# A change to a kernel

A Trainium2 kernel in raw Bass. Each change is traced through the code before it is run; then its result is given, and at the end why.

## The kernel

This version passes the check below.

~~~python
from contextlib import ExitStack
import concourse.bass as bass
from concourse import mybir
from concourse.alu_op_type import AluOpType as ALU
F32 = mybir.dt.float32
F32R = mybir.dt.float32r
I32 = mybir.dt.int32
ACT = mybir.ActivationFunctionType
P = 128
TILES = 4
HALVES = 2
ROWS = 8
RING = 8
COVER = {"cols": 1.0, "zt": 1.0, "h1": 0.25, "h2": 0.25, "y": 0.25}
COVER_STAGE = 2.5
LEAD = 7
SLOTS = 32
QUAD = 4
BANK = 512
HOT = 5
def build(nc, dense_t, ids, hot_ids, tables, hot_tables, w1, b1, w2, b2, w3, out):
    nf = len(tables)
    nh = len(hot_tables)
    feats = nf + nh + 1
    batch = dense_t.shape[1]
    n_super = TILES * P
    n_half = n_super // HALVES
    tiles_half = TILES // HALVES
    supers = batch // n_super
    groups = P // QUAD
    assert n_super // QUAD == P and batch % n_super == 0 and 2 * n_half == BANK
    pairs = feats * (feats - 1) // 2
    kz = 117
    n_kz = pairs // kz
    assert kz * n_kz == pairs
    d1, d2 = w1.shape[1], w2.shape[1]
    m1, m2 = d1 // P, d2 // P
    hot_rows = hot_tables[0].shape[0]
    kh = hot_rows // ROWS
    assert kh <= P and all(t.shape[0] == hot_rows for t in hot_tables)
    turn_groups = [list(range(f, min(f + 4, nf))) for f in range(0, nf, 4)]
    n_turn = len(turn_groups)
    fills_half = nh + tiles_half * n_turn
    per_fill = BANK // (QUAD * feats)
    n_gram = groups // per_fill
    assert n_gram * per_fill == groups
    gram_half = tiles_half * n_gram
    groups_half = tiles_half * groups
    pair_start = [q * feats - q * (q + 1) // 2 for q in range(feats)]
    col_groups = [list(range(q, min(q + 4, feats - 1))) for q in range(0, feats - 1, 4)]
    n_cols = len(col_groups)
    tail = ([("cols", g) for g in range(n_cols)] + [("zt", k) for k in range(n_kz)]
            + [("h1", m) for m in range(m1)] + [("h2", m) for m in range(m2)] + [("y", 0)])
    tail_count = {kind: len([1 for key in tail if key[0] == kind]) for kind in ("cols", "zt", "h1", "h2", "y")}
    tail_bank = {key: j % 2 for j, key in enumerate(tail)}
    tail_nth = {key: j // 2 for j, key in enumerate(tail)}
    tail_per = [len([j for j in range(len(tail)) if j % 2 == b]) for b in range(2)]
    parts = {"cols": 1, "zt": 1, "h1": n_kz + 1, "h2": m1, "y": 1}
    tail_steps = [("tail", key, part) for key in tail for part in range(parts[key[0]])]
    items = HALVES * nh
    chunks = items * ROWS
    assert items % 2 == 0 and nh >= 5
    def chunk_steps(at):
        step = [("chunk", at)]
        if (at + LEAD - 1) % (2 * ROWS) == 0:
            step.append(("ids", (at + LEAD) // (2 * ROWS)))
        return step
    early = 2 * ROWS
    first_steps = [("ids", 0)] + [step for at in range(early) for step in chunk_steps(at)]
    def plan(first, last):
        steps = []
        for half in range(HALVES):
            tail_half = [] if first and half == 0 else [(*step, half) for step in tail_steps]
            turns = [[("turn", half * tiles_half + k, g) for g in range(n_turn)] for k in range(tiles_half)]
            n = nh * ROWS - early
            tail_at = [0.0]
            for _, key, part, *_ in tail_half:
                ends = part == parts[key[0]] - 1 and key[1] == tail_count[key[0]] - 1
                tail_at.append(tail_at[-1] + (COVER_STAGE if ends else COVER[key[0]]))
            scale = 1.1 * n / tail_at[-1] if tail_half else 0
            turn_at = [(i * (n // ROWS) // n_turn + 1) * ROWS - 1 for i in range(n_turn)]
            for i in range(n):
                steps += [step for step, at in zip(tail_half, tail_at) if i - 1 < at * scale <= i]
                steps += chunk_steps(half * nh * ROWS + early + i)
                steps += [turn for turn, at in zip(turns[0], turn_at) if at == i]
            steps += [step for step, at in zip(tail_half, tail_at) if at * scale > n - 1]
            assert len([s for s in steps if s[0] == "tail" and s[3] == half]) == len(tail_half)
            m = half * gram_half
            for i in range(n_gram):
                steps += turns[1][i * n_turn // n_gram:(i + 1) * n_turn // n_gram]
                steps.append(("gram", m + i))
            m += n_gram
            at = (half + 1) * nh * ROWS
            for i in range(n_gram):
                steps.append(("gram", m + i))
                if half == 0 or not last:
                    for c in range(i * early // n_gram, (i + 1) * early // n_gram):
                        steps += chunk_steps(at + c)
            steps.append(("xt free",))
        return [step for step in steps if not last or step != ("ids", items // 2)]
    fill_steps = [("hot", s[1] // ROWS) if s[0] == "chunk" else s for s in first_steps + plan(True, True)
                  if s[0] == "turn" or (s[0] == "chunk" and s[1] % ROWS == 0)]
    fill_no = {step: n for n, step in enumerate(fill_steps)}
    fills = len(fill_steps)
    assert fills == HALVES * fills_half
    with ExitStack() as ctx:
        def sb(name, shape, dt=F32):
            return ctx.enter_context(nc.sbuf_tensor(name, shape, dt))
        def psum(name, shape):
            return ctx.enter_context(nc.psum_tensor(name, shape, F32))
        def sem(name):
            return ctx.enter_context(nc.semaphore(name))
        ident = sb("ident", [P, P])
        ids_sb = [sb(f"ids_sb{k}", [P, nf], I32) for k in range(TILES)]
        raw = [sb(f"raw{k}", [P, nf, P]) for k in range(TILES)]
        xt = sb("xt", [P, n_half, SLOTS])
        dense_sb = sb("dense_sb", [P, batch])
        hot_hi = sb("hot_hi", [P, nh, ROWS, P], F32R)
        hot_lo = sb("hot_lo", [P, nh, ROWS, P], F32R)
        ids_row = sb("ids_row", [nh, batch], F32R)
        pick = sb("pick", [nh, nh, P], F32R)
        row_no = sb("row_no", [P, ROWS])
        onehot = sb("onehot", [P, RING, n_half], F32R)
        gram = sb("gram", [P, groups_half, feats])
        z = sb("z", [P, QUAD, pairs])
        zt_hi = sb("zt_hi", [P, n_kz, n_half], F32R)
        zt_lo = sb("zt_lo", [P, n_kz, n_half], F32R)
        h1 = sb("h1", [P, m1, n_half])
        h1_hi = sb("h1_hi", [P, m1, n_half], F32R)
        h1_lo = sb("h1_lo", [P, m1, n_half], F32R)
        h2 = sb("h2", [P, m2, n_half])
        w1z_hi = sb("w1z_hi", [P, n_kz, d1], F32R)
        w1z_lo = sb("w1z_lo", [P, n_kz, d1], F32R)
        w1d_sb = sb("w1d_sb", [P, d1])
        w2_hi = sb("w2_hi", [P, m1, d2], F32R)
        w2_lo = sb("w2_lo", [P, m1, d2], F32R)
        w3_sb = sb("w3_sb", [P, m2])
        b1_sb = sb("b1_sb", [P, m1])
        b2_sb = sb("b2_sb", [P, m2])
        hot_in = [buf[0:kh, n * ROWS:(n + 1) * ROWS, :].rearrange("p a b -> p (a b)")
                  for buf, count in ((raw[3], 2), (raw[2], 2), (raw[1], 2)) for n in range(count)]
        assert len(hot_in) >= nh
        ids_row_in = xt[0:nh, :, :].rearrange("j b f -> j (b f)")[:, 0:batch].bitcast(I32)
        w1z_in = gram[:, :, :].rearrange("p g q -> p (g q)")[0:kz, 0:n_kz * d1]
        w2_in = z[:, :, :].rearrange("p s c -> p (s c)")[:, 0:m1 * d2]
        pick_in = z[0:nh, :, :].rearrange("j s c -> j (s c)")[:, 0:nh * P]
        x_ps = [psum(f"x_ps{b}", [P, BANK]) for b in range(3)]
        ids_ps = psum("ids_ps", [P, 2, n_half])
        gram_ps = [psum(f"gram_ps{b}", [P, BANK]) for b in range(2)]
        tail_ps = [psum(f"tail_ps{b}", [P, BANK]) for b in range(2)]
        slots_opened = sem("slots_opened")
        slot_ids_opened = sem("slot_ids_opened")
        ids_opened = sem("ids_opened")
        stages_opened = sem("stages_opened")
        ids_in = [sem(f"ids_in{k}") for k in range(TILES)]
        rows_in = [[sem(f"rows_in{k}_{g}") for g in range(n_turn)] for k in range(TILES)]
        hot_landed = [sem(f"hot_landed{j}") for j in range(nh)]
        ids_row_landed = sem("ids_row_landed")
        dense_in = sem("dense_in")
        weights_in = sem("weights_in")
        weights_rounded = sem("weights_rounded")
        weights_split = sem("weights_split")
        zt_rounded = sem("zt_rounded")
        h1_rounded = sem("h1_rounded")
        h1_split = sem("h1_split")
        ident_ready = sem("ident_ready")
        consts_ready = sem("consts_ready")
        hot_rounded = sem("hot_rounded")
        hot_split = sem("hot_split")
        ids_row_ready = sem("ids_row_ready")
        xt_cleared = sem("xt_cleared")
        ids_full = sem("ids_full")
        chunk_ready = sem("chunk_ready")
        chunk_used = sem("chunk_used")
        turn_full = [sem(f"turn_full{k}") for k in range(TILES)]
        x_copied = sem("x_copied")
        dense_copied = sem("dense_copied")
        gram_full = sem("gram_full")
        gram_act = sem("gram_act")
        gram_dve = sem("gram_dve")
        tail_full = {kind: sem(f"{kind}_full") for kind in tail_count}
        tail_copied = [sem(f"tail_copied{b}") for b in range(2)]
        y_stored = sem("y_stored")
        block = ctx.enter_context(nc.Block())
        def reach(eng, which, value):
            if not isinstance(value, int) or value > 0:
                eng.wait_ge(which, value)
        def gram_copy(eng, copy, done, quads, T, m):
            eng.wait_ge(gram_full, T * (HALVES * gram_half) + (m + 1))
            if m % gram_half == 0:
                reach(eng, tail_full["cols"], T * (HALVES * n_cols) + m // gram_half * n_cols)
            for s in quads:
                rows = slice(32 * s, 32 * s + 32)
                src = gram_ps[m % 2][rows, 0:per_fill * QUAD * feats].rearrange(
                    "p (g c) -> p g c", g=per_fill)[:, :, s * feats:(s + 1) * feats]
                last = copy(gram[rows, per_fill * (m % gram_half):per_fill * (m % gram_half + 1), :], src)
            last.then_inc(done, 1)
        def counted(T, half, per_half, more):
            return T * (HALVES * per_half) + ((half - 1) * per_half + more)
        def tail_copy(eng, copy, T, half, key):
            kind, j = key
            bank = tail_bank[key]
            ps = tail_ps[bank]
            eng.wait_ge(tail_full[kind], counted(T, half, tail_count[kind], j + 1))
            if kind == "cols":
                for c, q in enumerate(col_groups[j]):
                    src = ps[0:groups_half, c * P:(c + 1) * P].rearrange("g (s p) -> g s p", s=QUAD)[:, :, q + 1:feats]
                    last = copy(z[0:groups_half, :, pair_start[q]:pair_start[q] + feats - 1 - q], src)
            elif kind == "zt":
                src = ps[0:kz, 0:n_half].rearrange("p (s g) -> p g s", s=QUAD)
                nc.scalar.copy(zt_hi[0:kz, j, :].rearrange("p (g s) -> p g s", s=QUAD), src).then_inc(zt_rounded, 1)
                return
            elif kind == "h1":
                first = nc.scalar.activation(h1[:, j, :], ps[:, 0:n_half], ACT.Relu, bias=b1_sb[:, j:j + 1])
                first.then_inc(tail_copied[bank], 1)
                eng.wait_ge(tail_copied[bank], counted(T, half, tail_per[bank], tail_nth[key] + 1))
                nc.scalar.copy(h1_hi[:, j, :], h1[:, j, :]).then_inc(h1_rounded, 1)
                return
            elif kind == "h2":
                last = nc.scalar.activation(h2[:, j, :], ps[:, 0:n_half], ACT.Relu, bias=b2_sb[:, j:j + 1])
            else:
                last = nc.scalar.copy(dense_sb[0:1, bass.ds(counted(T, half, n_half, 0), n_half)], ps[0:1, 0:n_half])
            last.then_inc(tail_copied[bank], 1)
        def last_by_vector(key):
            return key[0] == "cols" and tail_bank[key] == 1
        def tail_split(dve, T, half, key):
            kind, j = key
            bank = tail_bank[key]
            if kind == "zt":
                dve.wait_ge(zt_rounded, counted(T, half, n_kz, j + 1))
                src = tail_ps[bank][0:kz, 0:n_half].rearrange("p (s g) -> p g s", s=QUAD)
                hi, lo = (part[0:kz, j, :].rearrange("p (g s) -> p g s", s=QUAD) for part in (zt_hi, zt_lo))
                nc.vector.tensor_tensor(lo, src, hi.bitcast(F32), ALU.subtract).then_inc(tail_copied[bank], 1)
            elif kind == "h1":
                dve.wait_ge(h1_rounded, counted(T, half, m1, j + 1))
                nc.vector.tensor_tensor(h1_lo[:, j, :], h1[:, j, :], h1_hi[:, j, :].bitcast(F32),
                                        ALU.subtract).then_inc(h1_split, 1)
        @block.sync
        def _(sp):
            for k in range(TILES):
                sp.dma_start(ids_sb[k][:, :], ids[:, k, :]).then_inc(ids_in[k], 16)
            sp.dma_start(ids_row_in, hot_ids).then_inc(ids_row_landed, 16)
            for j in range(nh):
                sp.dma_start(hot_in[j], hot_tables[j].rearrange("(p c) d -> p (c d)", c=ROWS)).then_inc(
                    hot_landed[j], 16)
            sp.dma_start(dense_sb[:, :], dense_t).then_inc(dense_in, 16)
            sp.dma_start(w1z_in.rearrange("p (k n) -> p k n", k=n_kz),
                         w1[0:pairs, :].rearrange("(k p) n -> p k n", p=kz)).then_inc(weights_in, 16)
            sp.dma_start(w1d_sb[:, :], w1[pairs:pairs + P, :]).then_inc(weights_in, 16)
            sp.dma_start(w3_sb[:, :], w3).then_inc(weights_in, 16)
            sp.dma_start(b1_sb[:, :], b1).then_inc(weights_in, 16)
            sp.dma_start(b2_sb[:, :], b2).then_inc(weights_in, 16)
            sp.wait_ge(ids_row_ready, 2)
            sp.dma_start(w2_in.rearrange("p (k n) -> p k n", k=m1),
                         w2.rearrange("(k p) n -> p k n", p=P)).then_inc(weights_in, 16)
            with sp.Fori(1, supers) as T:
                for k in range(TILES):
                    sp.wait_ge(turn_full[k], T * n_turn)
                    sp.sem_inc(slot_ids_opened, 1)
                    sp.dma_start(ids_sb[k][:, :], ids[:, bass.ds(T * TILES + k, 1), :].rearrange(
                        "p o f -> p (o f)")).then_inc(ids_in[k], 16)
        @block.gpsimd
        def _(pool):
            nc.gpsimd.memset(ident[:, :], 0.0).then_inc(consts_ready, 1)
            nc.gpsimd.memset(pick_in, 0.0).then_inc(consts_ready, 1)
            pool.wait_ge(consts_ready, 2)
            nc.gpsimd.affine_select(out=ident[:, :], in_=ident[:, :], compare_op=ALU.not_equal, fill=1.0, base=0,
                                    pattern=[[-1, P]], channel_multiplier=1).then_inc(ident_ready, 1)
            pick3 = pick_in.rearrange("j (k p) -> j k p", k=nh)
            nc.gpsimd.affine_select(out=pick3, in_=pick3, compare_op=ALU.not_equal, fill=1.0, base=0,
                                    pattern=[[-1, nh], [0, P]], channel_multiplier=1).then_inc(consts_ready, 1)
            nc.gpsimd.iota(row_no[:, :], pattern=[[1, ROWS]], base=0, channel_multiplier=ROWS,
                           allow_small_or_imprecise_dtypes=True).then_inc(consts_ready, 1)
            def gathers(T):
                for k in range(TILES):
                    pool.wait_ge(ids_in[k], (T + 1) * 16)
                    reach(pool, turn_full[k], T * n_turn)
                    if isinstance(T, int) and k > 0:
                        pool.wait_ge(hot_split, nh)
                    pool.sem_inc(slots_opened, 1)
                    for g, fs in enumerate(turn_groups):
                        for f in fs:
                            nc.gpsimd.indirect_dma_start(
                                out=raw[k][:, f, :], out_offset=None, in_=tables[f],
                                in_offset=bass.IndirectOffsetOnAxis(ap=ids_sb[k][:, f:f + 1], axis=0),
                            ).then_inc(rows_in[k][g], 16)
            gathers(0)
            with pool.Fori(1, supers) as T:
                gathers(T)
        @block.tensor
        def _(pe):
            def x_free(T, n):
                reach(pe, x_copied, T * fills + (n - (len(x_ps) - 1) if n > 0 else 0))
                return x_ps[n % len(x_ps)]
            def turn_rows(T, k, g):
                pe.wait_ge(rows_in[k][g], (T + 1) * (16 * len(turn_groups[g])))
                ps = x_free(T, fill_no["turn", k, g])
                for c, f in enumerate(turn_groups[g]):
                    last = nc.tensor.transpose(ps[:, c * P:(c + 1) * P], raw[k][:, f, :], ident[:, :])
                last.then_inc(turn_full[k], 1)
            def hot_ids_spread(T, pair):
                reach(pe, chunk_ready, T * chunks + pair * 2 * ROWS)
                pe.sem_inc(ids_opened, 1)
                for i in range(2):
                    half, j = divmod(2 * pair + i, nh)
                    last = nc.tensor.matmul(ids_ps[:, i, :], pick[:, j, :],
                                            ids_row[:, bass.ds(T * n_super + half * n_half, n_half)],
                                            start=True, stop=True)
                last.then_inc(ids_full, 1)
            def hot_chunk(T, at):
                item, c = divmod(at, ROWS)
                half, j = divmod(item, nh)
                n = fill_no["hot", item]
                ps = (x_free(T, n) if c == 0 else x_ps[n % len(x_ps)])[:, 0:n_half]
                if isinstance(T, int) and T == 0 and half == 0 and c == 0:
                    pe.wait_ge(hot_split, j + 1)
                pe.wait_ge(chunk_ready, T * chunks + (at + 1))
                for table in (hot_hi, hot_lo):
                    last = nc.tensor.matmul(ps, table[0:kh, j, c, :], onehot[0:kh, at % RING, :],
                                            start=(c == 0 and table is hot_hi), stop=(c == ROWS - 1 and table is hot_lo))
                last.then_inc(chunk_used, 1)
            def products(T, m):
                for done in (gram_act, gram_dve):
                    reach(pe, done, T * (HALVES * gram_half) + (m - 1))
                for g in range(per_fill):
                    b = ((m % gram_half) * per_fill + g) * QUAD
                    col = g * QUAD * feats
                    last = nc.tensor.matmul(gram_ps[m % 2][:, col:col + QUAD * feats],
                                            xt[:, b:b + QUAD, :].rearrange("p b f -> p (b f)"),
                                            xt[:, b:b + QUAD, 0:feats], start=True, stop=True)
                last.then_inc(gram_full, 1)
            def tail_has(kind, T, half):
                for b in range(2):
                    nth = [tail_nth[key] for key in tail if key[0] == kind and tail_bank[key] == b]
                    if nth:
                        pe.wait_ge(tail_copied[b], counted(T, half, tail_per[b], max(nth) + 1))
            def tail_step(T, key, part, half):
                kind, j = key
                bank = tail_bank[key]
                ps = tail_ps[bank]
                if part == 0:
                    if j == 0:
                        if kind == "cols":
                            for done in (gram_act, gram_dve):
                                pe.wait_ge(done, counted(T, half, gram_half, gram_half))
                        elif kind == "h2":
                            pe.wait_ge(h1_split, counted(T, half, m1, m1))
                        else:
                            tail_has({"zt": "cols", "h1": "zt", "y": "h2"}[kind], T, half)
                    reach(pe, tail_copied[bank], counted(T, half, tail_per[bank], tail_nth[key]))
                    if kind in ("cols", "zt"):
                        pe.sem_inc(stages_opened, 1)
                if kind == "cols":
                    for c, q in enumerate(col_groups[j]):
                        last = nc.tensor.transpose(ps[0:groups_half, c * P:(c + 1) * P], gram[:, :, q], ident[:, :])
                elif kind == "zt":
                    for s in range(QUAD):
                        last = nc.tensor.transpose(ps[0:kz, s * groups_half:(s + 1) * groups_half],
                                                   z[0:groups_half, s, j * kz:(j + 1) * kz],
                                                   ident[0:groups_half, 0:groups_half])
                elif kind == "h1":
                    w = slice(j * P, (j + 1) * P)
                    if part == 0:
                        last = nc.tensor.matmul(ps[:, 0:n_half], w1d_sb[:, w],
                                                dense_sb[:, bass.ds(counted(T, half, n_half, 0), n_half)],
                                                start=True, stop=False)
                    else:
                        k = part - 1
                        for n, (a, b) in enumerate(((w1z_hi, zt_hi), (w1z_hi, zt_lo), (w1z_lo, zt_hi))):
                            last = nc.tensor.matmul(ps[:, 0:n_half], a[0:kz, k, w], b[0:kz, k, :],
                                                    start=False, stop=(part == n_kz and n == 2))
                elif kind == "h2":
                    for n, (a, b) in enumerate(((w2_hi, h1_hi), (w2_hi, h1_lo), (w2_lo, h1_hi))):
                        last = nc.tensor.matmul(ps[:, 0:n_half], a[:, part, j * P:(j + 1) * P], b[:, part, :],
                                                start=(part == 0 and n == 0), stop=(part == m1 - 1 and n == 2))
                else:
                    for c in range(m2):
                        last = nc.tensor.matmul(ps[0:1, 0:n_half], w3_sb[:, c:c + 1], h2[:, c, :],
                                                start=(c == 0), stop=(c == m2 - 1))
                if part == parts[kind] - 1:
                    last.then_inc(tail_full[kind], 1)
            def walk(T, steps):
                for kind, *what in steps:
                    if kind == "ids":
                        hot_ids_spread(T + what[0] // (items // 2), what[0] % (items // 2))
                    elif kind == "chunk":
                        hot_chunk(T + what[0] // chunks, what[0] % chunks)
                    elif kind == "turn":
                        turn_rows(T, *what)
                    elif kind == "tail":
                        tail_step(T, *what)
                    elif kind == "gram":
                        half, first = divmod(what[0], gram_half)
                        if first % n_gram == 0:
                            k = half * tiles_half + first // n_gram
                            pe.wait_ge(x_copied, T * fills + (fill_no["turn", k, n_turn - 1] + 1))
                            pe.wait_ge(dense_copied, T * HALVES + (half + 1))
                        products(T, *what)
            pe.wait_ge(ident_ready, 1)
            pe.wait_ge(ids_row_ready, 2)
            walk(0, first_steps)
            pe.wait_ge(weights_in, 6 * 16)
            pe.wait_ge(weights_split, 2)
            pe.wait_ge(dense_in, 16)
            walk(0, plan(True, False))
            with pe.Fori(1, supers - 1) as T:
                walk(T, plan(False, False))
            walk(supers - 1, plan(False, True))
            for _, key, part in tail_steps:
                tail_step(supers, key, part, 0)
        @block.scalar
        def _(act):
            copy = nc.scalar.copy
            def hot_copy(T, at):
                T, at = T + at // chunks, at % chunks
                half, j = divmod(at // ROWS, nh)
                act.wait_ge(chunk_used, T * chunks + (at + 1))
                copy(xt[:, :, nf + j], x_ps[fill_no["hot", at // ROWS] % len(x_ps)][:, 0:n_half]).then_inc(x_copied, 1)
                if j == 0:
                    copy(xt[:, :, nf + nh], dense_sb[:, bass.ds(T * n_super + half * n_half, n_half)]
                         ).then_inc(dense_copied, 1)
            def walk(T, steps):
                waiting, grams = [], 0
                for kind, *what in steps:
                    if kind == "chunk":
                        at = what[0]
                        if at % ROWS == ROWS - 1:
                            if at // ROWS % nh < early // ROWS and at >= early:
                                waiting.append(at)
                            else:
                                hot_copy(T, at)
                    elif kind == "xt free":
                        for m, at in enumerate(waiting):
                            if m == 0:
                                act.wait_ge(gram_full, T * (HALVES * gram_half) + grams)
                            hot_copy(T, at)
                        waiting = []
                    elif kind == "turn":
                        k, g = what
                        fs = turn_groups[g]
                        act.wait_ge(turn_full[k], T * n_turn + (g + 1))
                        n = fill_no["turn", k, g]
                        b = (k % tiles_half) * P
                        src = x_ps[n % len(x_ps)][:, 0:len(fs) * P].rearrange("p (f b) -> p b f", b=P)
                        copy(xt[:, b:b + P, fs[0]:fs[-1] + 1], src).then_inc(x_copied, 1)
                    elif kind == "tail":
                        key, part, half = what
                        if part == parts[key[0]] - 1:
                            tail_copy(act, copy, T, half, key)
                    elif kind == "gram":
                        gram_copy(act, copy, gram_act, (0, 1), T, *what)
                        grams = what[0] + 1
            for j in range(nh):
                act.wait_ge(hot_landed[j], 16)
                copy(hot_hi[0:kh, j, :, :].rearrange("p c d -> p (c d)"), hot_in[j]).then_inc(hot_rounded, 1)
            act.wait_ge(xt_cleared, 1)
            act.wait_ge(dense_in, 16)
            walk(0, first_steps)
            act.wait_ge(weights_in, 6 * 16)
            for hi, rows, src in ((w1z_hi, kz, w1z_in), (w2_hi, P, w2_in)):
                copy(hi[0:rows, :, :].rearrange("p k n -> p (k n)"), src).then_inc(weights_rounded, 1)
            act.wait_ge(weights_split, 2)
            walk(0, plan(True, False))
            with act.Fori(1, supers - 1) as T:
                walk(T, plan(False, False))
            walk(supers - 1, plan(False, True))
            for key in tail:
                if not last_by_vector(key):
                    tail_copy(act, copy, supers, 0, key)
            act.wait_ge(tail_copied[0], supers * HALVES * tail_per[0])
            act.dma_start(out, dense_sb[0:1, :]).then_inc(y_stored, 16)
            act.wait_ge(y_stored, 16)
        @block.vector
        def _(dve):
            copy = nc.vector.tensor_copy
            def make_chunk(T, at):
                item, c = divmod(at, ROWS)
                if at % (2 * ROWS) == 0:
                    dve.wait_ge(ids_full, T * (items // 2) + (item // 2 + 1))
                reach(dve, chunk_used, T * chunks + (at + 1 - RING))
                nc.vector.tensor_scalar(onehot[0:kh, at % RING, :], ids_ps[0:kh, item % 2, :],
                                        row_no[0:kh, c:c + 1], None, ALU.is_equal).then_inc(chunk_ready, 1)
            def walk(T, steps):
                for kind, *what in steps:
                    if kind == "chunk":
                        at = what[0] + LEAD
                        if at < chunks or not (isinstance(T, int) and T == supers - 1):
                            make_chunk(T + at // chunks, at % chunks)
                    elif kind == "tail":
                        key, part, half = what
                        if part == parts[key[0]] - 1:
                            tail_split(dve, T, half, key)
                    elif kind == "gram":
                        gram_copy(dve, copy, gram_dve, (2, 3), T, *what)
            dve.wait_ge(ids_row_landed, 16)
            copy(ids_row[:, :], ids_row_in).then_inc(ids_row_ready, 1)
            dve.wait_ge(ids_row_ready, 1)
            nc.vector.memset(xt[:, :, feats:], 0.0).then_inc(xt_cleared, 1)
            dve.wait_ge(consts_ready, 4)
            copy(pick[:, :, :].rearrange("j k p -> j (k p)"), pick_in).then_inc(ids_row_ready, 1)
            for j in range(nh):
                dve.wait_ge(hot_rounded, j + 1)
                nc.vector.tensor_tensor(hot_lo[0:kh, j, :, :].rearrange("p c d -> p (c d)"), hot_in[j],
                                        hot_hi[0:kh, j, :, :].rearrange("p c d -> p (c d)").bitcast(F32),
                                        ALU.subtract).then_inc(hot_split, 1)
            for at in range(LEAD):
                make_chunk(0, at)
            walk(0, first_steps)
            for n, (hi, lo, rows, src) in enumerate(((w1z_hi, w1z_lo, kz, w1z_in), (w2_hi, w2_lo, P, w2_in))):
                dve.wait_ge(weights_rounded, n + 1)
                hi, lo = (part[0:rows, :, :].rearrange("p k n -> p (k n)") for part in (hi, lo))
                nc.vector.tensor_tensor(lo, src, hi.bitcast(F32), ALU.subtract).then_inc(weights_split, 1)
            walk(0, plan(True, False))
            with dve.Fori(1, supers - 1) as T:
                walk(T, plan(False, False))
            walk(supers - 1, plan(False, True))
            for key in tail:
                if last_by_vector(key):
                    tail_copy(dve, copy, supers, 0, key)
                else:
                    tail_split(dve, supers, 0, key)
def kernel(**inputs):
    import numpy as np
    import concourse.bacc as bacc
    from concourse.bass_utils import run_bass_kernel_spmd
    batch, n_tables = inputs["ids"].shape
    rows = [inputs[f"tbl_{f}"].shape[0] for f in range(n_tables)]
    hot = sorted(range(n_tables), key=lambda f: rows[f])[:HOT]
    cold = [f for f in range(n_tables) if f not in hot]
    order = cold + hot + [n_tables]
    start = [i * (n_tables + 1) - i * (i + 1) // 2 for i in range(n_tables + 1)]
    pair_rows = [start[min(a, b)] + abs(a - b) - 1 for n, a in enumerate(order) for b in order[n + 1:]]
    w1 = np.asarray(inputs["W_top1"])
    ids = np.asarray(inputs["ids"])
    arrays = {
        "dense_t": inputs["r_dense_x"].T,
        "ids": ids[:, cold].reshape(batch // P, P, len(cold)).transpose(1, 0, 2),
        "hot_ids": ids[:, hot].T,
        "w1": np.concatenate([w1[pair_rows], w1[len(pair_rows):]]),
        "b1": np.asarray(inputs["b_top1"]).reshape(-1, P).T,
        "w2": inputs["W_top2"],
        "b2": np.asarray(inputs["b_top2"]).reshape(-1, P).T,
        "w3": np.asarray(inputs["W_top3"]).reshape(-1, P).T,
    }
    for f in range(n_tables):
        arrays[f"tbl_{f}"] = inputs[f"tbl_{f}"]
    arrays = {n: np.ascontiguousarray(a) for n, a in arrays.items()}
    nc = bacc.Bacc("TRN2", target_bir_lowering=False, num_devices=1)
    ap = {n: nc.dram_tensor(f"in_{n}", a.shape, mybir.dt.from_np(a.dtype), kind="ExternalInput").ap()
          for n, a in arrays.items()}
    y = nc.dram_tensor("y_out", (1, batch), F32, kind="ExternalOutput").ap()
    build(nc, ap["dense_t"], ap["ids"], ap["hot_ids"], [ap[f"tbl_{f}"] for f in cold], [ap[f"tbl_{f}"] for f in hot],
          ap["w1"], ap["b1"], ap["w2"], ap["b2"], ap["w3"], y)
    r = run_bass_kernel_spmd(nc, [{f"in_{n}": a for n, a in arrays.items()}], core_ids=[0])
    return r.results[0]["y_out"].reshape(batch, 1)
~~~

## The check

Each version is built for the chip and then run in the instruction-level simulator with its race detector on. The run must end, and the outputs must be finite and agree with the reference within bounds. A version can fail by a data race, a semaphore race, a deadlock, NaN or inf, wrong values, a read of memory that it has not written, or a refusal by the build. The simulator fills memory that was never written with NaN and refuses most reads of bytes that still belong to an earlier tile.

## Change 1, to the kernel above

~~~diff
--- before.py
+++ after.py
@@ -11,13 +11,14 @@
 HALVES = 2
 ROWS = 8
 RING = 8
-COVER = {"cols": 1.0, "zt": 1.0, "h1": 0.25, "h2": 0.25, "y": 0.25}
+COVER = {"cols": 1.0, "zt": 1.0, "h1": 0.2, "h2": 0.15, "y": 0.25}
 COVER_STAGE = 2.5
 LEAD = 7
+SLACK = 2
 SLOTS = 32
 QUAD = 4
 BANK = 512
-HOT = 5
+HOT = 6
 def build(nc, dense_t, ids, hot_ids, tables, hot_tables, w1, b1, w2, b2, w3, out):
     nf = len(tables)
     nh = len(hot_tables)
@@ -55,16 +56,21 @@
     tail_bank = {key: j % 2 for j, key in enumerate(tail)}
     tail_nth = {key: j // 2 for j, key in enumerate(tail)}
     tail_per = [len([j for j in range(len(tail)) if j % 2 == b]) for b in range(2)]
-    parts = {"cols": 1, "zt": 1, "h1": n_kz + 1, "h2": m1, "y": 1}
+    layer = {kind: [("hi", "hi", k) for k in range(n)] + [("lo", "hi", k) for k in range(n)]
+             + [("hi", "lo", k) for k in range(n)] for kind, n in (("h1", n_kz), ("h2", m1))}
+    layer["h1"].insert(0, ("w", "x", 0))
+    parts = {"cols": 1, "zt": 1, "h1": -(-len(layer["h1"]) // 2), "h2": -(-len(layer["h2"]) // 2), "y": 1}
     tail_steps = [("tail", key, part) for key in tail for part in range(parts[key[0]])]
     items = HALVES * nh
     chunks = items * ROWS
     assert items % 2 == 0 and nh >= 5
     def chunk_steps(at):
         step = [("chunk", at)]
-        if (at + LEAD - 1) % (2 * ROWS) == 0:
-            step.append(("ids", (at + LEAD) // (2 * ROWS)))
+        if (at + LEAD - SLACK) % (2 * ROWS) == 0:
+            step.append(("ids", (at + LEAD - SLACK) // (2 * ROWS)))
         return step
+    def made_at(at):
+        return [c for c in range(at, at + LEAD + 1) if at == max(c, c // (2 * ROWS) * (2 * ROWS) + SLACK) - LEAD]
     early = 2 * ROWS
     first_steps = [("ids", 0)] + [step for at in range(early) for step in chunk_steps(at)]
     def plan(first, last):
@@ -123,6 +129,7 @@
         onehot = sb("onehot", [P, RING, n_half], F32R)
         gram = sb("gram", [P, groups_half, feats])
         z = sb("z", [P, QUAD, pairs])
+        zt = sb("zt", [P, n_kz, n_half])
         zt_hi = sb("zt_hi", [P, n_kz, n_half], F32R)
         zt_lo = sb("zt_lo", [P, n_kz, n_half], F32R)
         h1 = sb("h1", [P, m1, n_half])
@@ -138,7 +145,7 @@
         b1_sb = sb("b1_sb", [P, m1])
         b2_sb = sb("b2_sb", [P, m2])
         hot_in = [buf[0:kh, n * ROWS:(n + 1) * ROWS, :].rearrange("p a b -> p (a b)")
-                  for buf, count in ((raw[3], 2), (raw[2], 2), (raw[1], 2)) for n in range(count)]
+                  for buf, count in ((raw[1], 2), (raw[2], 2), (raw[3], 2)) for n in range(count)]
         assert len(hot_in) >= nh
         ids_row_in = xt[0:nh, :, :].rearrange("j b f -> j (b f)")[:, 0:batch].bitcast(I32)
         w1z_in = gram[:, :, :].rearrange("p g q -> p (g q)")[0:kz, 0:n_kz * d1]
@@ -161,6 +168,7 @@
         weights_rounded = sem("weights_rounded")
         weights_split = sem("weights_split")
         zt_rounded = sem("zt_rounded")
+        zt_split = sem("zt_split")
         h1_rounded = sem("h1_rounded")
         h1_split = sem("h1_split")
         ident_ready = sem("ident_ready")
@@ -208,39 +216,39 @@
                     last = copy(z[0:groups_half, :, pair_start[q]:pair_start[q] + feats - 1 - q], src)
             elif kind == "zt":
                 src = ps[0:kz, 0:n_half].rearrange("p (s g) -> p g s", s=QUAD)
-                nc.scalar.copy(zt_hi[0:kz, j, :].rearrange("p (g s) -> p g s", s=QUAD), src).then_inc(zt_rounded, 1)
-                return
+                first = nc.scalar.copy(zt[0:kz, j, :].rearrange("p (g s) -> p g s", s=QUAD), src)
             elif kind == "h1":
                 first = nc.scalar.activation(h1[:, j, :], ps[:, 0:n_half], ACT.Relu, bias=b1_sb[:, j:j + 1])
-                first.then_inc(tail_copied[bank], 1)
-                eng.wait_ge(tail_copied[bank], counted(T, half, tail_per[bank], tail_nth[key] + 1))
-                nc.scalar.copy(h1_hi[:, j, :], h1[:, j, :]).then_inc(h1_rounded, 1)
-                return
             elif kind == "h2":
                 last = nc.scalar.activation(h2[:, j, :], ps[:, 0:n_half], ACT.Relu, bias=b2_sb[:, j:j + 1])
             else:
                 last = nc.scalar.copy(dense_sb[0:1, bass.ds(counted(T, half, n_half, 0), n_half)], ps[0:1, 0:n_half])
-            last.then_inc(tail_copied[bank], 1)
+            if kind in ("zt", "h1"):
+                rows, whole, hi, rounded = (kz, zt, zt_hi, zt_rounded) if kind == "zt" else (P, h1, h1_hi, h1_rounded)
+                first.then_inc(tail_copied[bank], 1)
+                eng.wait_ge(tail_copied[bank], counted(T, half, tail_per[bank], tail_nth[key] + 1))
+                nc.scalar.copy(hi[0:rows, j, :], whole[0:rows, j, :]).then_inc(rounded, 1)
+            else:
+                last.then_inc(tail_copied[bank], 1)
         def last_by_vector(key):
             return key[0] == "cols" and tail_bank[key] == 1
         def tail_split(dve, T, half, key):
             kind, j = key
-            bank = tail_bank[key]
             if kind == "zt":
                 dve.wait_ge(zt_rounded, counted(T, half, n_kz, j + 1))
-                src = tail_ps[bank][0:kz, 0:n_half].rearrange("p (s g) -> p g s", s=QUAD)
-                hi, lo = (part[0:kz, j, :].rearrange("p (g s) -> p g s", s=QUAD) for part in (zt_hi, zt_lo))
-                nc.vector.tensor_tensor(lo, src, hi.bitcast(F32), ALU.subtract).then_inc(tail_copied[bank], 1)
+                nc.vector.tensor_tensor(zt_lo[0:kz, j, :], zt[0:kz, j, :], zt_hi[0:kz, j, :].bitcast(F32),
+                                        ALU.subtract).then_inc(zt_split, 1)
             elif kind == "h1":
                 dve.wait_ge(h1_rounded, counted(T, half, m1, j + 1))
                 nc.vector.tensor_tensor(h1_lo[:, j, :], h1[:, j, :], h1_hi[:, j, :].bitcast(F32),
                                         ALU.subtract).then_inc(h1_split, 1)
         @block.sync
         def _(sp):
-            for k in range(TILES):
-                sp.dma_start(ids_sb[k][:, :], ids[:, k, :]).then_inc(ids_in[k], 16)
+            sp.dma_start(ids_sb[0][:, :], ids[:, 0, :]).then_inc(ids_in[0], 16)
             sp.dma_start(ids_row_in, hot_ids).then_inc(ids_row_landed, 16)
             for j in range(nh):
+                if 0 < j < TILES:
+                    sp.dma_start(ids_sb[j][:, :], ids[:, j, :]).then_inc(ids_in[j], 16)
                 sp.dma_start(hot_in[j], hot_tables[j].rearrange("(p c) d -> p (c d)", c=ROWS)).then_inc(
                     hot_landed[j], 16)
             sp.dma_start(dense_sb[:, :], dense_t).then_inc(dense_in, 16)
@@ -276,7 +284,7 @@
                     pool.wait_ge(ids_in[k], (T + 1) * 16)
                     reach(pool, turn_full[k], T * n_turn)
                     if isinstance(T, int) and k > 0:
-                        pool.wait_ge(hot_split, nh)
+                        pool.wait_ge(hot_split, min(2 * k, nh))
                     pool.sem_inc(slots_opened, 1)
                     for g, fs in enumerate(turn_groups):
                         for f in fs:
@@ -343,10 +351,12 @@
                         if kind == "cols":
                             for done in (gram_act, gram_dve):
                                 pe.wait_ge(done, counted(T, half, gram_half, gram_half))
+                        elif kind == "h1":
+                            pe.wait_ge(zt_rounded, counted(T, half, n_kz, n_kz))
                         elif kind == "h2":
-                            pe.wait_ge(h1_split, counted(T, half, m1, m1))
+                            pe.wait_ge(h1_rounded, counted(T, half, m1, m1))
                         else:
-                            tail_has({"zt": "cols", "h1": "zt", "y": "h2"}[kind], T, half)
+                            tail_has({"zt": "cols", "y": "h2"}[kind], T, half)
                     reach(pe, tail_copied[bank], counted(T, half, tail_per[bank], tail_nth[key]))
                     if kind in ("cols", "zt"):
                         pe.sem_inc(stages_opened, 1)
@@ -358,21 +368,26 @@
                         last = nc.tensor.transpose(ps[0:kz, s * groups_half:(s + 1) * groups_half],
                                                    z[0:groups_half, s, j * kz:(j + 1) * kz],
                                                    ident[0:groups_half, 0:groups_half])
-                elif kind == "h1":
+                elif kind in layer:
+                    products_of = layer[kind]
                     w = slice(j * P, (j + 1) * P)
-                    if part == 0:
-                        last = nc.tensor.matmul(ps[:, 0:n_half], w1d_sb[:, w],
-                                                dense_sb[:, bass.ds(counted(T, half, n_half, 0), n_half)],
-                                                start=True, stop=False)
-                    else:
-                        k = part - 1
-                        for n, (a, b) in enumerate(((w1z_hi, zt_hi), (w1z_hi, zt_lo), (w1z_lo, zt_hi))):
-                            last = nc.tensor.matmul(ps[:, 0:n_half], a[0:kz, k, w], b[0:kz, k, :],
-                                                    start=False, stop=(part == n_kz and n == 2))
-                elif kind == "h2":
-                    for n, (a, b) in enumerate(((w2_hi, h1_hi), (w2_hi, h1_lo), (w2_lo, h1_hi))):
-                        last = nc.tensor.matmul(ps[:, 0:n_half], a[:, part, j * P:(j + 1) * P], b[:, part, :],
-                                                start=(part == 0 and n == 0), stop=(part == m1 - 1 and n == 2))
+                    for n in range(2 * part, min(2 * part + 2, len(products_of))):
+                        a, b, k = products_of[n]
+                        if b == "lo" and k == 0 and j == 0:
+                            if kind == "h1":
+                                pe.wait_ge(zt_split, counted(T, half, n_kz, n_kz))
+                            else:
+                                pe.wait_ge(h1_split, counted(T, half, m1, m1))
+                        if b == "x":
+                            weights, moving = w1d_sb[:, w], dense_sb[:, bass.ds(counted(T, half, n_half, 0), n_half)]
+                        elif kind == "h1":
+                            weights = {"hi": w1z_hi, "lo": w1z_lo}[a][0:kz, k, w]
+                            moving = {"hi": zt_hi, "lo": zt_lo}[b][0:kz, k, :]
+                        else:
+                            weights = {"hi": w2_hi, "lo": w2_lo}[a][:, k, w]
+                            moving = {"hi": h1_hi, "lo": h1_lo}[b][:, k, :]
+                        last = nc.tensor.matmul(ps[:, 0:n_half], weights, moving,
+                                                start=(n == 0), stop=(n == len(products_of) - 1))
                 else:
                     for c in range(m2):
                         last = nc.tensor.matmul(ps[0:1, 0:n_half], w3_sb[:, c:c + 1], h2[:, c, :],
@@ -388,6 +403,9 @@
                     elif kind == "turn":
                         turn_rows(T, *what)
                     elif kind == "tail":
+                        if isinstance(T, int) and T == 0 and what == [tail[0], 0, 1]:
+                            pe.wait_ge(weights_in, 6 * 16)
+                            pe.wait_ge(weights_split, 2)
                         tail_step(T, *what)
                     elif kind == "gram":
                         half, first = divmod(what[0], gram_half)
@@ -399,8 +417,6 @@
             pe.wait_ge(ident_ready, 1)
             pe.wait_ge(ids_row_ready, 2)
             walk(0, first_steps)
-            pe.wait_ge(weights_in, 6 * 16)
-            pe.wait_ge(weights_split, 2)
             pe.wait_ge(dense_in, 16)
             walk(0, plan(True, False))
             with pe.Fori(1, supers - 1) as T:
@@ -448,6 +464,11 @@
                         if part == parts[key[0]] - 1:
                             tail_copy(act, copy, T, half, key)
                     elif kind == "gram":
+                        if isinstance(T, int) and T == 0 and what[0] == 0:
+                            act.wait_ge(weights_in, 6 * 16)
+                            for hi, rows, src in ((w1z_hi, kz, w1z_in), (w2_hi, P, w2_in)):
+                                copy(hi[0:rows, :, :].rearrange("p k n -> p (k n)"), src).then_inc(weights_rounded, 1)
+                            act.wait_ge(weights_split, 2)
                         gram_copy(act, copy, gram_act, (0, 1), T, *what)
                         grams = what[0] + 1
             for j in range(nh):
@@ -456,10 +477,6 @@
             act.wait_ge(xt_cleared, 1)
             act.wait_ge(dense_in, 16)
             walk(0, first_steps)
-            act.wait_ge(weights_in, 6 * 16)
-            for hi, rows, src in ((w1z_hi, kz, w1z_in), (w2_hi, P, w2_in)):
-                copy(hi[0:rows, :, :].rearrange("p k n -> p (k n)"), src).then_inc(weights_rounded, 1)
-            act.wait_ge(weights_split, 2)
             walk(0, plan(True, False))
             with act.Fori(1, supers - 1) as T:
                 walk(T, plan(False, False))
@@ -475,6 +492,11 @@
             copy = nc.vector.tensor_copy
             def make_chunk(T, at):
                 item, c = divmod(at, ROWS)
+                if isinstance(T, int) and T == 0 and item < nh and c == 0:
+                    dve.wait_ge(hot_rounded, item + 1)
+                    nc.vector.tensor_tensor(hot_lo[0:kh, item, :, :].rearrange("p c d -> p (c d)"), hot_in[item],
+                                            hot_hi[0:kh, item, :, :].rearrange("p c d -> p (c d)").bitcast(F32),
+                                            ALU.subtract).then_inc(hot_split, 1)
                 if at % (2 * ROWS) == 0:
                     dve.wait_ge(ids_full, T * (items // 2) + (item // 2 + 1))
                 reach(dve, chunk_used, T * chunks + (at + 1 - RING))
@@ -483,33 +505,29 @@
             def walk(T, steps):
                 for kind, *what in steps:
                     if kind == "chunk":
-                        at = what[0] + LEAD
-                        if at < chunks or not (isinstance(T, int) and T == supers - 1):
-                            make_chunk(T + at // chunks, at % chunks)
+                        for at in made_at(what[0]):
+                            if at < chunks or not (isinstance(T, int) and T == supers - 1):
+                                make_chunk(T + at // chunks, at % chunks)
                     elif kind == "tail":
                         key, part, half = what
                         if part == parts[key[0]] - 1:
                             tail_split(dve, T, half, key)
                     elif kind == "gram":
+                        if isinstance(T, int) and T == 0 and what[0] == 0:
+                            for n, (hi, lo, rows, src) in enumerate(((w1z_hi, w1z_lo, kz, w1z_in), (w2_hi, w2_lo, P, w2_in))):
+                                dve.wait_ge(weights_rounded, n + 1)
+                                hi, lo = (part[0:rows, :, :].rearrange("p k n -> p (k n)") for part in (hi, lo))
+                                nc.vector.tensor_tensor(lo, src, hi.bitcast(F32), ALU.subtract).then_inc(weights_split, 1)
                         gram_copy(dve, copy, gram_dve, (2, 3), T, *what)
             dve.wait_ge(ids_row_landed, 16)
             copy(ids_row[:, :], ids_row_in).then_inc(ids_row_ready, 1)
             dve.wait_ge(ids_row_ready, 1)
-            nc.vector.memset(xt[:, :, feats:], 0.0).then_inc(xt_cleared, 1)
             dve.wait_ge(consts_ready, 4)
             copy(pick[:, :, :].rearrange("j k p -> j (k p)"), pick_in).then_inc(ids_row_ready, 1)
-            for j in range(nh):
-                dve.wait_ge(hot_rounded, j + 1)
-                nc.vector.tensor_tensor(hot_lo[0:kh, j, :, :].rearrange("p c d -> p (c d)"), hot_in[j],
-                                        hot_hi[0:kh, j, :, :].rearrange("p c d -> p (c d)").bitcast(F32),
-                                        ALU.subtract).then_inc(hot_split, 1)
             for at in range(LEAD):
                 make_chunk(0, at)
+            nc.vector.memset(xt[:, :, feats:], 0.0).then_inc(xt_cleared, 1)
             walk(0, first_steps)
-            for n, (hi, lo, rows, src) in enumerate(((w1z_hi, w1z_lo, kz, w1z_in), (w2_hi, w2_lo, P, w2_in))):
-                dve.wait_ge(weights_rounded, n + 1)
-                hi, lo = (part[0:rows, :, :].rearrange("p k n -> p (k n)") for part in (hi, lo))
-                nc.vector.tensor_tensor(lo, src, hi.bitcast(F32), ALU.subtract).then_inc(weights_split, 1)
             walk(0, plan(True, False))
             with dve.Fori(1, supers - 1) as T:
                 walk(T, plan(False, False))
~~~

### Trace

1. Hunks in order.
- Constants: `COVER` for h1/h2 shrinks, `SLACK = 2`, `HOT` 5→6.
- `layer` lists the matmuls of h1 and h2; `parts` becomes two matmuls per part.
- `chunk_steps` moves the "ids" step; `made_at` maps a step to the chunks VectorE makes.
- New SBUF `zt`; `hot_in` order becomes raw[1], raw[2], raw[3]; new semaphore `zt_split`.
- `tail_copy`/`tail_split`: zt goes PSUM→`zt`→`zt_hi`, and `zt_lo` comes from SBUF.
- Sync: `ids_sb[1..3]` loads interleave with the hot tables. Pool: gathers wait `min(2 * k, nh)`.
- PE: h1 waits `zt_rounded`, h2 waits `h1_rounded`; the lo products wait the split semaphores; the weights wait moves to the first tail step.
- ScalarE and VectorE: weight rounding/splitting moves to gram 0 of T=0; `hot_lo` is made inside `make_chunk`; the `xt` memset moves after seven chunks.

2. Shapes. `kz = 117` with a fitting pair count gives feats 27, pairs 351, n_kz 3. Now nh=6, nf=20, n_turn=5, fills = 2*(6+10) = 32, chunks 96, per_fill 4, n_gram 8. `len(hot_in)` is 6, equal to nh, and raw has 20 rows ≥ 16. `pick_in` needs 768 of z's 1404 floats. The assert that all hot tables have equal rows depends on unprinted table sizes, so it stays a small open risk.

3. Space. `w1z_in` must fit 1728 floats (d1 at most 512 in multiples of 128), and `w2_in` 1404 (m1*d2 ≤ 1404, so d2 256 with m1 4). Bytes per partition: ident 512, ids 320, raw 40960, xt 32768, hot 49152, pick 3072, row_no 32, onehot 8192, gram 6912, z 5616, three zt 9216, three h1 12288, h2 2048, w1z 12288, w1d 2048, w2 8192, small 32: 193648. `dense_sb` and `ids_row` add 8*batch. Batch is unprinted; 2048 gives 210032, under the about 208 KiB that the Trainium skill gives as usable (224 KiB less 16). A batch of 2560 would exceed it. Tight, and not proven; nothing printed shows it breaking.

4. Fills and banks. Is 32 not being a multiple of 3 a problem? Fill 31 uses bank 1, and fill 1 of the next T uses bank 1 waiting only 32T-1. But fill 0, earlier on the same queue, waited `x_copied` 32T, so bank 1 is empty. `turn_at` with n=32: 7, 7, 15, 23, 31; two turns at one step are both taken, in the order `fill_no` records. The order for ScalarE matches because it walks the same list, deferring only items 0 and 1 of the next half, after all the current half's turns.

5. Chunk schedule. `made_at(0)` gives chunk 7; steps 1..8 give 8..15; steps 9 and 10 give nothing; step 11 gives 16, 17, 18; step 12 gives 19. Chunks 0..6 are made before. PE's "ids" follows chunk 11 with pair 1 and waits `chunk_ready` 16, which chunk 15 (step 8, needing `chunk_used` 8) supplies. VectorE's step 11 needs `ids_full` 2, and then used 9, 10, 11. No cycle: PE's ids step sits directly after chunk 11 with nothing between. Overwriting `ids_ps` happens only after all 16 reads of the older pair.
Middle: steps 27, 43, 59, 75 give pairs 2..5. Step 91 gives pair 6, that is (T+1, 0); step 107 gives (T+1, 1). 96 is a multiple of 16, so step 107 makes chunks 16..18 of T+1, and step 111 makes its 22; the next walk starts at 16 with 23. None is skipped. Last trip: `("ids", 6)` is removed and `at < chunks` stops VectorE at 95.

6. Hot tables. Could a gather overwrite staging still being read? k=1 waits `hot_split` 2, and raw[1] holds tables 0 and 1; k=2 waits 4, k=3 waits 6. Each split first waited `hot_rounded, item + 1`, so ScalarE's read is finished too. Splits are done for items 0..5 with c=0 at T=0 only (item 5's chunk 40 at step 33, before k=1's turns). PE's `hot_split, j + 1` therefore meets in order. For gathers of k=3, needed in half 1, no circularity exists.

7. The memset move. `xt` aliases `ids_row_in`; VectorE waited `ids_row_ready` 1 after its copy, before the later memset. ScalarE writes xt only after `xt_cleared`. Do the first seven chunks need ScalarE past that wait? They need only `hot_rounded` 1 and PE's `ids_full` 1; PE needs `ident_ready` and `ids_row_ready` 2. Both come earlier, so it does not hang.

8. Weights. `w1z_in` lies in gram and `w2_in` in z. ScalarE rounds, waits `weights_split` 2, and then copies gram rows 0-63. VectorE waits both roundings, splits, then writes rows 64-127. Its own reads precede its writes on a strict FIFO. z is first written by cols in half 1, later. PE's removed waits reappear at `[tail[0], 0, 1]`: `what` is [("cols",0),0,1] in half 1 of T=0, the first tail step, so w1, w2, w3 are covered. ScalarE's bias reads follow its own `weights_in` wait. PE's gram product 0 requires no weights, hence no cycle with ScalarE and VectorE waiting on each other there.

9. Tail sums. h1 has 1+9 = 10 matmuls, 5 parts; n=0 starts and n=9 stops. hi·hi, lo·hi, hi·lo are the same three products. With m1 4, h2 has 12 matmuls in 6 parts; `w` is columns of output j and k the input block. The lo wait at j=0, k=0 precedes all lo uses, also those of later j. Removed `tail_has` for h1: `zt_rounded` 3 implies all `zt_hi`.

10. Reuse. Does ScalarE overwrite `zt` or `zt_hi` while VectorE or PE still reads the older half? ScalarE waits `tail_full["zt"]`, which PE signals after its earlier h1 matmuls (matmuls complete in program order), and those waited `zt_split`. `h1` and `h1_lo` are protected alike through `h1_split`, waited in h2 before its lo products.

11. `tail_copied`. zt now increments from ScalarE after the PSUM read, so bank release is valid. ScalarE's wait for nth+1 then orders its reading of `zt`. In the final pass VectorE increments bank 1 for cols 1, 3, 5, while zt 0 (index 7, nth 3) is ScalarE's: PE waited base+3 before transposing it, so the base+4 wait is only met by ScalarE's own copy. Its VectorE reading is SBUF only, all operands starting at partition 0.

12. Weighing. The riskiest new access is the gather over hot staging with the reduced wait, closed by `min(2 * k, nh)` plus the reversed `hot_in`. Next is the `zt` reuse, closed by the `zt_split` wait. Left open are the space margin and the sixth table's row count, neither decided by printed lines. The forecast is that it passes; a build refusal would be the likeliest failure.

Verdict before the run: it passes the check (chance of passing: 87 in 100).

### Result

The version failed with a data race.

~~~text
RaceCondition: Single-core race (core 0)
WRITE(gram) without proper synchronization with prior op READ(gram) which is DVE instruction #65, but this WRITE is only synchronized with DVE instructions through #57.
Prior Instruction I-5084 : DVE TensorTensor wait:S[weights_rounded]>=1 out=[dt.float32r@w1z_lo_set:[[1536, 117], [1, 1536]]] in=[dt.float32@gram_set:[[1728, 117], [1, 1536]], dt.float32@w1z_hi_set:[[1536, 117], [1, 1536]]] op=AluOpType.subtract  update:S[weights_split]++1
Current Instruction I-5088 : DVE TensorCopy wait:S[gram_full]>=1 out=[dt.float32@gram_set+110592:[[1728, 32], [1, 108]]] in=[dt.float32@gram_ps0_set+32822:[[512, 32], [108, 4], [1, 27]]] 
~~~

## Trying a fix

The current instruction is VectorE's first `gram_copy`: it waits `gram_full` 1 and writes `gram` from partition 64 (110592 = 64 * 1728), columns 0 to 107. The prior one, VectorE #65, is the `w1z_lo` split, reading `w1z_in`, partitions 0 to 116, columns 0 to 1535 of `gram`. The bytes overlap, and the write is ordered only after VectorE work through #57. Before the change PE waited `weights_split` 2 ahead of every product, so `gram_full` carried that order. The change moved PE's wait to the first tail step, after gram 0; queue order, on which step 8 relies, does not complete the read. VectorE must itself wait for the splits before writing. Restoring PE's early wait would deadlock, since the splits now follow the `early` steps and PE's chunks. ScalarE's path already waits; `z` is written after PE's tail wait.

~~~diff
--- before.py
+++ after.py
@@ -519,4 +519,5 @@
                                 hi, lo = (part[0:rows, :, :].rearrange("p k n -> p (k n)") for part in (hi, lo))
                                 nc.vector.tensor_tensor(lo, src, hi.bitcast(F32), ALU.subtract).then_inc(weights_split, 1)
+                            dve.wait_ge(weights_split, 2)
                         gram_copy(dve, copy, gram_dve, (2, 3), T, *what)
             dve.wait_ge(ids_row_landed, 16)
~~~

The wait stands between both weight splits and VectorE's first write of `gram`, so the reported read is complete before the copy. Exactly two increments exist, both issued earlier on VectorE and needing only ScalarE's two roundings, so the count is reachable and no cycle forms. No space or semaphore is added. The main risk is a second race hidden behind this one, in the `zt` reuse or the moved hot splits; their semaphore chains appear complete. Chance of passing: 88 in 100.

The patched version passed the check.

The run confirms that ordering the gram copies after the splits clears the race, and shows no second fault; the patched version was not run on a chip. The patch cures the fault. It asks for one count more than the reported read needs: a wait for 1 would cover that read, and PE's wait before the first tail step already protects `z`. The printed code shows no other place to mend.

## Why change 1 failed

The rule that decides the case: a VectorE write needs a wait or an explicit drain that covers the completion of an earlier VectorE instruction's read of its bytes, even though both run on one engine. It comes from the message, which counts how far the writer is synchronized with its own engine. Before the change these lines were protected through PE's `gram_full`, and VectorE needed no wait of its own.

For the chip, the Trainium skill on VectorE calls the per-op DRAIN a start-to-start gap and gives stale reads after writes as measured. The case here is a write after a read, with the `w2_in` subtract between the two. The same page's model holds an instruction until every earlier Vector instruction has finished when its output starts in another quadrant than the last output in that memory. Here the copy's output starts at partition 64 and that of the subtract before it, `w2_lo`, at partition 0. By that model a chip would not meet this race, and the wait writes into the code an order that the hold already gives; the message does not count such a hold.

The trace in hindsight. Step 8 went wrong: "Its own reads precede its writes on a strict FIFO." Issue order on VectorE was taken as completion order, with no semaphore named. The code showed otherwise: `dve.wait_ge(ids_row_ready, 1)` follows VectorE's own copy before the memset of aliased `xt`, and ScalarE's moved block ends in `act.wait_ge(weights_split, 2)` before its `gram_copy`, while the VectorE block had no counterpart until the patched version.

Step 8 noted that PE's wait had moved to `what == [tail[0], 0, 1]`, but asked only about PE's weights and a cycle, not about what the old wait had ordered for VectorE.

Step 9 supposed m1 4 without a printed value; the message's 1536 with n_kz 3 does give d1 512. Step 12 then named a build refusal as the likeliest failure.

To carry over. When a wait on one engine is moved later, list the accesses on other engines that it ordered through a third semaphore; for a VectorE write over bytes an earlier VectorE instruction reads, name the wait that covers that read's completion.
